# A change to a kernel

A Trainium2 kernel in raw Bass. Each change is traced through the code before it is run; then its result is given, and at the end why.

## The inputs

From the reference program:

~~~python
kernel_name = 'mk_conv_preact_d4_conv_nchw256_r4_29c0bb'
~~~

The reference program's inputs, by name, type and shape:

~~~text
x: float32 [16, 64, 16, 16]
L0_conv_od1_ca: float32 [16, 64]
L0_conv_od1_fs: float32 [64, 16]
L0_conv_od1_fc: float32 [64, 16]
L0_conv_od1_ff: float32 [64, 16]
L0_conv_od1_fw: float32 [64, 16]
L0_conv_od1_sp: float32 [1, 64, 3, 3]
L0_conv_od1_W: float32 [64, 64]
L0_conv_bn1_g: float32 [64]
L0_conv_bn1_b: float32 [64]
L0_conv_bn1_m: float32 [64]
L0_conv_bn1_v: float32 [64]
L0_conv_od2_ca: float32 [16, 64]
L0_conv_od2_fs: float32 [64, 16]
L0_conv_od2_fc: float32 [64, 16]
L0_conv_od2_ff: float32 [128, 16]
L0_conv_od2_fw: float32 [128, 16]
L0_conv_od2_sp: float32 [1, 64, 3, 3]
L0_conv_od2_W: float32 [128, 64]
L0_conv_bn2_g: float32 [128]
L0_conv_bn2_b: float32 [128]
L0_conv_bn2_m: float32 [128]
L0_conv_bn2_v: float32 [128]
L0_conv_proj_w: float32 [64, 128]
L0_conv_bn3_g: float32 [64]
L0_conv_bn3_b: float32 [64]
L0_conv_bn3_m: float32 [64]
L0_conv_bn3_v: float32 [64]
L0_conv_ca_w1: float32 [4, 64]
L0_conv_ca_w2: float32 [64, 4]
L0_conv_sa_w: float32 [1, 2, 7, 7]
L1_conv_Wk: float32 [64, 64]
L1_conv_bk: float32 [64]
L1_conv_Wq: float32 [64, 64]
L1_conv_bq: float32 [64]
L1_conv_Wv: float32 [64, 64]
L1_conv_bv: float32 [64]
L1_conv_Wr: float32 [64, 64]
L1_conv_br: float32 [64]
L1_conv_w_dw: float32 [64, 2]
L2_conv_W3: float32 [64, 64, 3, 3]
L2_conv_W1: float32 [64, 64]
L2_conv_b: float32 [64, 8]
L3_conv_w_qk: float32 [128, 64]
L3_conv_qk_g: float32 [128]
L3_conv_qk_b: float32 [128]
L3_conv_qk_m: float32 [128]
L3_conv_qk_v: float32 [128]
L3_conv_w_v: float32 [64, 64]
L3_conv_v_g: float32 [64]
L3_conv_v_b: float32 [64]
L3_conv_v_m: float32 [64]
L3_conv_v_v: float32 [64]
L3_conv_w_pe: float32 [64, 1, 5, 5]
L3_conv_pe_g: float32 [64]
L3_conv_pe_b: float32 [64]
L3_conv_pe_m: float32 [64]
L3_conv_pe_v: float32 [64]
L3_conv_w_proj: float32 [64, 64]
L3_conv_pr_g: float32 [64]
L3_conv_pr_b: float32 [64]
L3_conv_pr_m: float32 [64]
L3_conv_pr_v: float32 [64]
~~~

## The kernel

This version passes the check below. Parts that the changes do not touch are left out, as marked.

~~~python
from contextlib import ExitStack
import numpy as np
import concourse.bass as bass
from concourse import mybir
P = 128
C = 64
NB = 16
NP = NB // 2
W = 16
HW = W * W
CH = NP // 2
NG = NP // 2
GB = 2 * NG
NK = HW // P
# ... lines 15 to 19 left out
ROWS = (W + 2) * W
# ... lines 21 to 31 left out
BN1, BN2, BN3, BNQ, BNK, BNV, BNPE, BNPR = range(8)
PE_HALF = 8
NBN = 10
PARAM = [("g", NBN), ("b", NBN), ("m", NBN), ("v", NBN), ("bk", 1), ("br", 1), ("bv", 1), ("w0", 1), ("hb", 8), ("pe", 25), ("pe4", 10)]
def places(table):
    at, out = 0, {}
    for name, n in table:
        out[name] = (at, at + n)
        at += n
    return out, at
PE_ROWS = 4
# ... lines 43 to 56 stand in the diff
    return jj if s == 0 else 2 + 2 * jj + s - 1
CHAIN = ([("norm", 0)] + [(n, 0) for n in ("ctx", "gate", "taps", "conv", "spread")] + [("y1",)]
         + [(n, 1) for n in ("ctx", "gate", "taps", "conv", "spread")]
         + [("y2", 0), ("y3", 0), ("y2", 1), ("y3", 1), ("mlp1",), ("mlp2",), ("h4T", 0), ("h4T", 1), ("conv7",),
            ("add", 0), ("add", 1)]
         + [("norm", 1), ("in1", 0), ("in1", 1), ("pyramid",), ("levels", 0), ("levels", 1), ("levels_T", 0),
            ("levels_T", 1), ("scores1", 0), ("scores1", 1), ("mix", 0), ("mix", 1), ("out1", 0), ("out1", 1)]
         + [("norm", 2), ("het", 0), ("het", 1)])
LAG = 3
def pos_step(j):
    return 4 if j + 1 < CH else 2
SCHEDULE = []
for n in range(len(CHAIN) + LAG):
    if n < len(CHAIN):
        SCHEDULE.append((*CHAIN[n], 0))
    if n == CHAIN.index(("ctx", 1)):
# ... lines 73 to 75 left out
TAIL = [("y2", 0, 1), ("mlp1", 0), ("mlp2", 0), ("y2", 1, 1), ("h4T", 0, 0), ("y3", 0, 1), ("h4T", 1, 0), ("y3", 1, 1), ("conv7", 0),
        ("mlp1", 1), ("mlp2", 1), ("add", 0, 0), ("add", 1, 0), ("h4T", 0, 1), ("h4T", 1, 1), ("norm", 1, 0), ("in1", 0, 0),
        ("conv7", 1), ("in1", 1, 0), ("add", 0, 1), ("add", 1, 1), ("pyramid", 0), ("norm", 1, 1)]
# ... lines 79 to 82 left out
SCHEDULE += [("norm", 2, 0), ("het_x", 0, 0), ("het_x", 1, 0), ("mix", 0, 1), ("apply", 0), ("out1", 0, 1), ("mix", 1, 1),
             ("het", 0, 0, 0, 7), ("out1", 1, 1), ("het", 0, 0, 7, 9), ("het", 1, 0, 0, 3), ("norm", 2, 1), ("apply", 1),
             ("het", 1, 0, 3, 9), ("stats3", 0, 0),
             ("het_x", 0, 1), ("stats3", 1, 0), ("het", 0, 1, 0, 6), ("norm", 3, 0), ("het", 0, 1, 6, 9), ("het_x", 1, 1),
# ... lines 87 to 95 left out
def program(nc, x_in, const_in, weight_in, param_in, out):
# ... lines 97 to 99 left out
    X_AXIS = mybir.AxisListType.X
# ... lines 101 to 105 left out
    with ExitStack() as ctx:
        def sb(name, cols, dt=F32):
            return ctx.enter_context(nc.sbuf_tensor(name, [P, cols], dt))[:, :]
        def sem(name):
            return ctx.enter_context(nc.semaphore(name))
        psum = ctx.enter_context(nc.psum_tensor("psum", [P, 8 * 512], F32))
        def bank(n, a=0, b=512):
            return psum[:, n * 512 + a:n * 512 + b]
        X = sb("X", NP * HW).rearrange("p (t n) -> p t n", t=NP)
# ... lines 115 to 137 left out
        bn_s, bn_t, bn_ve = sm(NBN), sm(NBN), sm(NBN)
# ... lines 139 to 154 left out
        pe_w, pe4_w = sm(25), sm(10)
        km_s, km_t = sm(HG), sm(HG)
# ... lines 157 to 208 left out
        q3, k3 = (take(2 * 512).rearrange("p (s t m) -> p s t m", s=2, t=8) for _ in range(2))
        km = take(2 * 4 * 512).rearrange("p (s t h m) -> p s t h m", s=2, t=8, h=HG)
# ... lines 211 to 230 left out
        x_loaded = [sem(f"x_loaded{j}") for j in range(CH)]
# ... lines 232 to 245 left out
        S = {n: sem(n) for n in names}
# ... lines 247 to 269 left out
        where = {}
# ... lines 271 to 280 left out
        def _(pe):
# ... lines 282 to 285 left out
            def group_means(l, g, kind="small"):
                if l == 2 and g == 0:
                    kind = "bulk"
                n = claim(pe, ("gn", l, g), gn_coef[g], l + 1, kind)
                if l == 0 and g == 0:
                    pe.wait_ge(zeros_ready, 1)
                if g == 0:
                    keep_clock(n, (9, 4, 2, 0)[l])
                pe.wait_ge(gn_mv[g], NG * (l + 1))
                if l == 0:
                    pe.wait_ge(pairavg_loaded, 16)
                mm(bank(n, 0, 8), cst("pairavg"), mv[l][:, 4 * g:4 * g + 4, :].rearrange("p t s -> p (t s)"),
                   start=True, stop=True).then_inc(gn_avg[g], 1)
            conv_in = [(xn0, ctx1, xmean, "ca1", "gates1", 4), (h1, ctx2, hsum1, "ca2", "gates2", 6)]
            def context(i, g):
# ... lines 301 to 310 left out
            def gates(i, g):
# ... lines 312 to 323 left out
            def tap_sums(i, g):
# ... lines 325 to 337 left out
            def shift_taps(i, g):
# ... lines 339 to 361 left out
            def y1(g):
                for j in (2 * g, 2 * g + 1):
# ... lines 364 to 366 left out
                    for q in range(2):
                        t = 2 * j + q
                        last = mm(bank(n, q * HW, (q + 1) * HW), wd1[:, t, :], xn0[:, t, W:W + HW], start=True, stop=True)
# ... lines 370 to 447 left out
                            at = (q * NK + k) * 128
                            last = mm(bank(n, at, at + 128), xn1[:, t, k * 128:(k + 1) * 128], wt(w),
                                      start=True, stop=True)
                    last.then_inc(mm_sem, 1)
            def pyramid(g):
                pe.wait_ge(xT_ready, 2 * g + 2)
# ... lines 454 to 459 stand in the diff
                                      xT[:, k, 4 * g:4 * g + 4, :].rearrange("p t c -> p (t c)"),
                                      start=(k == 0), stop=(k == NK - 1))
                        last.then_inc(lT_mm, 1)
            def level_back(j, s):
                g = j // 2
                pe.wait_ge(lT_ready, (g * 2 + s) * NK)
                step = j * 2 + s - 1
                n = claim(pe, ("l", step), el_ready[g], 2 * level_step(j % 2, s) + 2)
# ... lines 468 to 472 left out
            def exp_T(j, s):
                g = j // 2
                step = level_step(j % 2, s)
                pe.wait_ge(el_ready[g], 2 * step + 2)
                n = claim(pe, ("elT", g, step), elT_ready[g], step + 1)
# ... lines 478 to 567 left out
            def het(jj, g, first, beyond):
                j = 2 * g + jj
                pe.wait_ge(xn_ready[g], 2 * NG + 2 * jj + 2)
                for tap in range(first, beyond):
                    dy, dx = divmod(tap, 3)
                    for b, p in QUADRANTS:
                        rows = slice(C * b, C * b + C)
                        last = mm(bank(where[("het", j, b)], 0, HW)[C * p:C * p + C, :], hetW[rows, tap, :],
                                  xn_pad[rows, 2 * j + p, dy:dy + W, dx:dx + W], start=False, stop=(tap == 8),
# ... lines 577 to 586 left out
            def keys_values3(j, kind):
                pe.wait_ge(xn_ready[j // 2], 3 * NG + 2 * (j % 2) + 2)
                at_k = claim(pe, ("k3", j), *((k3_ready, j) if j else (km_ready, HG)), "M")
# ... lines 590 to 606 left out
            def block3_pos(j, dx):
                if dx == 0:
# ... lines 609 to 611 left out
                for c in range(4):
                    last = mm(bank(n)[32 * c:32 * c + 32, :], w4[:, c % 2, dx, :],
                              v4[:, j % 2, c, :].rearrange("p (t y x) -> p t y x", t=2, y=20)[:, :, 0:W, dx:dx + W], start=(dx == 0), stop=(dx + 1 == columns(j)),
                              tile_position=(0, 32 * c))
                if dx + 1 == columns(j):
                    last.then_inc(pe_mm, 1)
            def scores3(t):
                j = t // 2
                if t % 2 == 0:
                    pe.wait_ge(q3_ready, j + 1)
                    pe.wait_ge(km_ready, HG * (j + 1))
                banks = [claim(pe, ("s", 4 * t + r), ssub_ready, 4 * t + r + 1, "S") for r in range(4)]
                for a2 in range(2):
                    for c in range(2):
                        a = 4 * (t % 2) + 2 * a2 + c
                        for r in range(4):
                            rows = slice(32 * r, 32 * r + 32)
                            last = mm(bank(banks[r], a2 * 256, a2 * 256 + 256)[64 * c:64 * c + 64, :],
                                      q3[rows, j % 2, a, :], km[rows, j % 2, a, :, :].rearrange("p h m -> p (h m)"),
# ... lines 631 to 662 left out
                    last = tr(bank(n, a2 * 128, a2 * 128 + 128), ob[:, t % 2, a2, :], ident)
                last.then_inc(oT_mm, 1)
            def out3(t, kind="M"):
                pe.wait_ge(opp_ready, t + 1)
                n = claim(pe, ("y3out", t), yout_ready, t + 1, kind)
                mm(bank(n, 0, HW), wt("pW"), opp[:, t % 2, :], start=True, stop=True).then_inc(y3out_mm, 1)
# ... lines 669 to 675 stand in the diff
                     "het": het, "start3": start3}
            for name, *at in SCHEDULE:
                if name in steps:
                    steps[name](*at)
            scores3(0)
            het(1, 1, 6, 9)
# ... lines 682 to 684 left out
            for w in range(NT):
# ... lines 686 to 691 left out
                if w == 2:
                    group_means(3, 1, "M")
# ... lines 694 to 699 left out
                if 1 <= j < CH - 1 and r8 == 2:
                    keys_values3(j + 1, "pos")
                if j + 1 < CH and r8 == 4:
                    queries3(j + 1)
                if r8 == 6 and j + 1 < CH:
# ... lines 705 to 720 left out
        def _(dve):
# ... lines 722 to 724 left out
            def step(ins):
# ... lines 726 to 732 left out
            def gn_stats(l, t, src_sem, value):
                dve.wait_ge(src_sem, value)
                v.bn_stats(stats[l][:, t, :], X[:, t, :]).then_inc(dve_small, 1)
# ... lines 736 to 742 left out
            def gn_variance(l, g):
# ... lines 744 to 748 left out
                step(v.tensor_tensor(gn_d[l][:, c], mv[l][:, c, 0], avg[:, :, 0], ALU.subtract))
                step(v.tensor_tensor(gn_d2[l][:, c], gn_d[l][:, c], gn_d[l][:, c], ALU.mult))
                v.scalar_tensor_tensor(out=gn_ve[l][:, c], in0=gn_d2[l][:, c], scalar=GN_EPS, in1=avg[:, :, 1],
                                       op0=ALU.add, op1=ALU.add).then_inc(gn_var[g], 1)
            def gn_coefs(l, g):
# ... lines 754 to 757 left out
                v.scalar_tensor_tensor(out=gn_nb[l][:, c], in0=avg[:, :, 0], scalar=-1.0, in1=gn_rs[l][:, c],
                                       op0=ALU.mult, op1=ALU.mult).then_inc(gn_coef[g], 1)
            def gn_apply(l, t, dst):
                dve.wait_ge(gn_coef[t // NG], l + 1)
                src = X[:, t, :]
                if len(dst.shape) == 3:
                    src = src.rearrange("p (y x) -> p y x", y=W)
                v.tensor_scalar(dst, src, gn_rs[l][:, t:t + 1], gn_nb[l][:, t:t + 1], ALU.mult, ALU.add)\
# ... lines 766 to 772 left out
            def norm(l, g):
                if l == 0:
# ... lines 775 to 777 left out
                    if g == 0:
                        dve.wait_ge(param_loaded, 16)
                        v.tensor_scalar(bn_ve, par("v"), 1e-5, None, ALU.add).then_inc(bn_ve_ready, 1)
# ... lines 781 to 783 left out
                    v.tensor_tensor(xmean[:, c], gn_d[0][:, c], gn_rs[0][:, c], ALU.mult).then_inc(xmean_ready, 1)
# ... lines 785 to 806 left out
            def context(i, g):
                dve.wait_ge(ctx_mm[i], g + 1)
                v.tensor_scalar((ctx1, ctx2)[i][:, NG * g:NG * (g + 1)], bank(where[("ctx", i, g)], 0, NG),
                                (1.0, 1.0 / HW)[i], 0.0, ALU.mult, ALU.max).then_inc(ctx_ready[i], 1)
            def gates(i, g):
                if i == 0 and g == 0:
# ... lines 813 to 815 left out
                    v.tensor_tensor(bn_t, par("b"), bn_t, ALU.subtract).then_inc(bn_ready, 1)
                    dve.wait_ge(bn_ready, 1)
                gate = (gate1, gate2)[i]
                c = slice(NG * g, NG * (g + 1))
                dve.wait_ge(gate_tanh[i], g + 1)
                v.tensor_scalar(gate[:, :, c], gate[:, :, c], 0.5, 0.5, ALU.mult, ALU.add).then_inc(gate_ready[i], 1)
# ... lines 822 to 835 left out
            def map_input(i, g):
                for j in (2 * g, 2 * g + 1):
                    c = slice(2 * j, 2 * j + 2)
                    dve.wait_ge(map_ready[i], 2 * j + 2)
                    if i == 0:
                        dve.wait_ge(y1_mm, j + 1)
                        v.scalar_tensor_tensor(out=xs0[:, c, :], in0=sp_map[0][:, c, :], scalar=1.0,
                                               in1=bank(where[("y1", j)]).rearrange("p (t n) -> p t n", t=2),
                                               op0=ALU.add, op1=ALU.mult).then_inc(xs_ready[0], 1)
                    else:
                        dve.wait_ge(h1_ready, 2 * j + 2)
                        v.scalar_tensor_tensor(out=hs1[:, c, :], in0=sp_map[1][:, c, :], scalar=1.0,
                                               in1=h1[:, c, W:W + HW], op0=ALU.add, op1=ALU.mult).then_inc(xs_ready[1], 1)
            def later_weights():
                dve.wait_ge(w_late, 16)
                dve.wait_ge(const_loaded, 16)
                v.tensor_tensor(w0br, par("w0"), par("br"), ALU.mult).then_inc(bias_ready, 1)
                for at, of in ((km_s, bn_s), (km_t, bn_t)):
                    v.tensor_scalar(at, cst("headmask"), of[:, BNK:BNK + 1], None, ALU.mult).then_inc(kms_ready, 1)
                v.tensor_reduce(hb_sum, par("hb"), X_AXIS, ALU.add).then_inc(bias_ready, 1)
                v.tensor_tensor(wr_s, wt("Wr"), wt("w0_row"), ALU.mult).then_inc(row_ready, 1)
# ... lines 857 to 861 left out
            def channel_mlp1(g):
                c = slice(NG * g, NG * (g + 1))
                dve.wait_ge(h3_ready, NG * (g + 1))
                v.tensor_scalar(pooled[:, 0, c], hsum3[:, c], 1.0 / HW, None, ALU.mult).then_inc(mean_ready, 1)
# ... lines 866 to 869 left out
                v.tensor_tensor(mlp_s[0:8, c], mlp_r[0:8, 0, c], mlp_r[0:8, 1, c], ALU.add).then_inc(mlp1_ready, 1)
            def channel_gate(g):
                dve.wait_ge(cag_tanh, g + 1)
                own = cag[:, NG * g:NG * (g + 1)]
                v.tensor_scalar(own, own, 0.5, 0.5, ALU.mult, ALU.add).then_inc(cag_ready, 1)
            def tokens4(jj, g):
                if g == 0:
                    dve.wait_ge(cag_ready, 1)
                    for t in (2 * jj, 2 * jj + 1):
                        v.tensor_scalar(h4[:, t, :], h3[:, t, :], cag[:, t:t + 1], None, ALU.mult).then_inc(h4_ready, 1)
# ... lines 880 to 892 left out
            def mean4(g):
                dve.wait_ge(sT_part, 4 * (g + 1))
                own_images = sT[:, 0, :, g, :, :].rearrange("p k q i -> p k (q i)")
                v.tensor_scalar(own_images, own_images, 1.0 / C, None, ALU.mult).then_inc(sT_ready, 1)
            def add0(jj, g):
# ... lines 898 to 901 left out
                gate = psum[:, at:at + 1024].rearrange("p (t n) -> p t n", t=2)[:, :, 0:HW]
# ... lines 903 to 912 left out
            def keys_max(j):
# ... lines 914 to 917 left out
                v.tensor_scalar(kbias[:, c], kmax[:, c], -1.0, par("bk"), ALU.mult, ALU.add).then_inc(kbias_ready, 1)
            def level_max(j, s):
# ... lines 920 to 927 left out
                step(v.tensor_reduce(lmax[s][:, c], src, X_AXIS, ALU.max))
                v.tensor_scalar(lbias[s][:, c], lmax[s][:, c], -1.0, None, ALU.mult).then_inc(lbias_ready[j // 2], 1)
            def tokens(j):
                c = slice(2 * j, 2 * j + 2)
                dve.wait_ge(qT_mm, j + 1)
                v.tensor_tensor(qT[:, c, :, :].rearrange("p t k c -> p (t k) c"),
                                bank(where[("qT", j)]).rearrange("p (t c) -> p t c", t=4),
                                wt("bq_row").unsqueeze(1).broadcast_to([P, 4, 128]), ALU.add).then_inc(ql_ready, 1)
# ... lines 936 to 941 left out
            def queries_norm(j):
                dve.wait_ge(qexp_ready, j + 1)
                c = slice(8 * j, 8 * j + 8)
                step(v.tensor_reduce(qsum[:, c], q_view(j), X_AXIS, ALU.add))
                v.reciprocal(qrec[:, c], qsum[:, c]).then_inc(qrec_ready, 1)
            def scores_in(t):
# ... lines 948 to 952 left out
                step(v.reciprocal(lrec[:, t, :], lsum[:, t, :]))
                dve.wait_ge(amax_ready, t + 1)
                v.scalar_tensor_tensor(out=abias[:, t, :], in0=amax[:, t, :], scalar=-1.0, in1=lrec[:, t, :],
                                       op0=ALU.mult, op1=ALU.mult).then_inc(arec_ready, 1)
            def mixing(j):
# ... lines 958 to 964 left out
                for t in ts:
                    at[t] = mark(v.tensor_scalar(mix[:, t, 0:C], att[:, t, 0, :], arec[:, t, 0:1], None, ALU.mult))
                for s in (1, 2):
                    for t in ts:
                        dve.wait_ge(dve_small, at[t])
                        at[t] = mark(v.scalar_tensor_tensor(out=mix[:, t, 0:C], in0=att[:, t, s, :],
                                                            scalar=arec[:, t, s:s + 1], in1=mix[:, t, 0:C],
                                                            op0=ALU.mult, op1=ALU.add))
                for t in ts:
                    dve.wait_ge(dve_small, at[t])
                    at[t] = mark(v.tensor_tensor(mix[:, t, 0:C], mix[:, t, 0:C], wt("w1_row")[:, 0:C], ALU.mult))
                dve.wait_ge(dve_small, krecs)
                for t in ts:
                    dve.wait_ge(cw_mm, t + 1)
                    dve.wait_ge(dve_small, at[t])
                    v.scalar_tensor_tensor(out=mix2[:, t, 0:C], in0=bank(where[("cw", t)], 0, C),
                                           scalar=krec[:, t:t + 1], in1=mix[:, t, 0:C],
                                           op0=ALU.mult, op1=ALU.add).then_inc(mix_ready, 1)
            def add_out1(t):
                dve.wait_ge(y1out_mm, t + 1)
                v.scalar_tensor_tensor(out=X[:, t, :], in0=bank(where[("y1out", t)], 0, HW), scalar=w0br,
                                       in1=X[:, t, :], op0=ALU.add, op1=ALU.add).then_inc(x_ready[1], 1)
# ... lines 987 to 1001 left out
            def mix1(jj, g):
                if jj == 0 and g == 0:
                    dve.wait_ge(bias_ready, 2)
                    dve.wait_ge(vb_mm, 1)
                    v.tensor_tensor(w0br, w0br, bank(where["vb"], 0, 1), ALU.add).then_inc(bias_ready, 1)
# ... lines 1007 to 1017 left out
                gn_aggr(3, g, jj)
            def stats3_in_order(jj, g):
                if (jj, g) != (0, 1):
                    stats3(jj, g)
            def start3():
                first_keys()
                stats3(0, 1)
# ... lines 1025 to 1036 stand in the diff
                v.tensor_tensor(acc[:, s:s + 2, :].rearrange("p s n -> p (s n)"), bank(where[("pe", j)]),
                                low[:, 2 * j:2 * j + 2, :].rearrange("p t n -> p (t n)"), ALU.add).then_inc(acc_ready, 1)
            def column_tap(j, q, dy):
                t = 2 * j + q
                if dy == 0:
# ... lines 1042 to 1048 stand in the diff
            def softmax_max(w):
                dve.wait_ge(s_mm, w + 1)
                src = bank(where[("s", w)]).rearrange("p (h m) -> p h m", h=HEADS)
                v.tensor_reduce(smax[:, w, :], src, X_AXIS, ALU.max).then_inc(smax_ready, 1)
            def softmax_in(w):
                src = bank(where[("s", w)]).rearrange("p (h m) -> p h m", h=HEADS)
                dve.wait_ge(smax_ready, w + 1)
                if w >= NE:
                    dve.wait_ge(e3_ready, w - NE + 1)
                v.tensor_tensor(s_sub[:, w % NE, :].rearrange("p (h m) -> p h m", h=HEADS), src,
                                smax[:, w, :].unsqueeze(2).broadcast_to([P, HEADS, AP_]), ALU.subtract)\
                    .then_inc(ssub_ready, 1)
            def normalise(t):
                dve.wait_ge(o_mm, 4 * (t + 1))
                if t >= 2:
                    dve.wait_ge(oT_mm, t - 1)
                src = bank(where[("o", t)], 0, AREA * 72).rearrange("p (g h e) -> p g h e", g=4, h=HEADS)
                v.reciprocal(orec[:, t, :, :], src[:, :, :, 8]).then_inc(orec_ready, 1)
                dve.wait_ge(orec_ready, t + 1)
                v.tensor_tensor(ob[:, t % 2, :, :].rearrange("p a (b h d) -> p (a b) h d", b=2, h=HEADS), src[:, :, :, 0:8],
                                orec[:, t, :, :].unsqueeze(3).broadcast_to([P, 4, HEADS, HD]), ALU.mult)\
                    .then_inc(ob_ready, 1)
# ... lines 1071 to 1077 stand in the diff
                    dve.wait_ge(y3out_mm, t - 1)
                v.scalar_tensor_tensor(out=opp[:, t % 2, :], in0=bank(where[("oT", t)], 0, HW), scalar=bn_t[:, BNPE:BNPE + 1],
                                       in1=acc[:, t % 4, :], op0=ALU.add, op1=ALU.add).then_inc(opp_ready, 1)
            def add_out3(t):
                dve.wait_ge(y3out_mm, t + 1)
                dve.wait_ge(xt_ready, t + 1)
                if t >= 4:
                    dve.wait_ge(stored[t % 4], 32 * (t // 4))
                v.scalar_tensor_tensor(out=yout[:, t % 4, :], in0=bank(where[("y3out", t)], 0, HW),
                                       scalar=bn_s[:, BNPR:BNPR + 1], in1=X[:, t, :], op0=ALU.mult, op1=ALU.add)\
                    .then_inc(yout_ready, 1)
            steps = {"norm": norm, "ctx": context, "gate": gates, "spread": map_input,
                     "later_weights": later_weights, "y3": pool_max, "mlp1": channel_mlp1, "mlp2": channel_gate, "h4T": tokens4,
                     "conv7": conv7, "add": add0, "in1": in1, "levels": levels1, "scores1": scores1, "mix": mix1,
                     "out1": out1, "apply": apply2, "stats3": stats3_in_order, "start3": start3}
            for name, *at in SCHEDULE:
                if name in steps:
                    steps[name](*at)
            for w in range(NT):
# ... lines 1097 to 1107 left out
                if w >= 8:
                    for q, dy in column_steps(w // 8 - 1).get(w % 8, ()):
                        column_tap(w // 8 - 1, q, dy)
# ... lines 1111 to 1129 left out
        def _(act):
            a = nc.scalar
            a.dma_start(X[:, 2:4, :], x_dram[:, 2:4, :]).then_inc(x_loaded[1], 16)
            def fill_values():
                act.wait_ge(zeros_ready, 1)
                a.activation(table_cell, zeros[:, 0:1], ACT.Silu)
                for g in range(2):
                    cells = va_half[g].rearrange("p t b h e -> p (t b h e)")
                    a.activation(cells, zeros[:, 0:1].broadcast_to([P, VA_COLS]), ACT.Copy).then_inc(values_filled, 1)
                act.wait_ge(values_filled, 2)
                for hh in range(2):
                    half = slice(64 * hh, 64 * hh + 64)
                    for g in range(2):
                        ones = va_half[g][half].rearrange("p t b (g h) e -> p (t b g) h e", h=2)
                        a.activation(ones[:, :, hh, 8], zeros[half, :], ACT.Copy, bias=1.0).then_inc(values_filled, 1)
            fill_values()
            def gates(i, g):
# ... lines 1147 to 1149 left out
                a.activation((gate1, gate2)[i][:, :, NG * g:NG * (g + 1)].rearrange("p (h k) t -> p h k t", h=2),
                             src[:, :, 0:n * NG].rearrange("p h (k t) -> p h k t", k=n), ACT.Tanh, scale=0.5)\
                    .then_inc(gate_tanh[i], 1)
            def taps_out(i, g):
                act.wait_ge(taps_mm[i], g + 1)
                a.activation(taps_x[i][g][:, :, 1:1 + W], bank(where[("taps", i, g)], 0, HW).rearrange("p (y x) -> p y x", y=W),
                             ACT.Copy).then_inc(taps_ready[i], 1)
            def input_gate(i, g):
                for t in range(NG * g, NG * (g + 1)):
                    act.wait_ge(map_mm[i], t + 1)
                    a.activation(sp_map[i][:, t, :], bank(where[("map", i, t)], 0, HW), ACT.Tanh,
                                 scale=0.5).then_inc(map_ready[i], 1)
            def silu1(g):
                act.wait_ge(dyn_ready[0], 3 * (g + 1))
                for t in range(NG * g, NG * (g + 1)):
                    act.wait_ge(xs_ready[0], t // 2 + 1)
                    a.activation(h1[:, t, W:W + HW], xs0[:, t, :], ACT.Silu,
                                 scale=sa1[:, 0, t:t + 1], bias=bn_t[:, BN1:BN1 + 1], accum_out=hsum1[:, t:t + 1])\
                        .then_inc(h1_ready, 1)
            def silu2(jj, g):
                act.wait_ge(dyn_ready[1], 3 * (g + 1))
                for t in (4 * g + 2 * jj, 4 * g + 2 * jj + 1):
                    for b in range(2):
                        act.wait_ge(y2_mm, 2 * t + b + 1)
                        a.activation(h2[:, t, b, :], bank(where[("y2", t, b)], 0, HW), ACT.Silu,
                                     scale=sa2[:, b, t:t + 1], bias=bn_t[:, BN2:BN2 + 1]).then_inc(h2_ready, 1)
            def silu3(jj, g):
                for t in (4 * g + 2 * jj, 4 * g + 2 * jj + 1):
                    act.wait_ge(y3_mm, t + 1)
                    a.activation(h3[:, t, :], bank(where[("y3", t)], 0, HW), ACT.Silu, scale=bn_s[:, BN3:BN3 + 1],
                                 bias=bn_t[:, BN3:BN3 + 1], accum_out=hsum3[:, t:t + 1]).then_inc(h3_ready, 1)
# ... lines 1181 to 1191 left out
            def second_scaled(jj, g):
                if g == 1:
                    act.wait_ge(cag_ready, 2)
                    for t in (NG + 2 * jj, NG + 2 * jj + 1):
                        a.activation(h4[:, t, :], h3[:, t, :], ACT.Copy, scale=cag[:, t:t + 1]).then_inc(h4_ready, 1)
# ... lines 1197 to 1200 left out
            def exp_keys(j):
                act.wait_ge(kbias_ready, j + 1)
                for q in range(2):
                    t = 2 * j + q
                    a.activation(ek[:, t, :], bank(where[("k", j)], q * HW, (q + 1) * HW), ACT.Exp,
                                 bias=kbias[:, t:t + 1], accum_out=ksum[:, t:t + 1]).then_inc(ek_ready, 1)
            def copy_T(key, mm_sem, step, j, dst, ready):
                act.wait_ge(mm_sem, step + 1)
                a.activation(dst[:, :, 2 * j:2 * j + 2, :].rearrange("p k t c -> p t k c"),
                             bank(where[(*key, step)]).rearrange("p (t k c) -> p t k c", t=2, k=NK), ACT.Copy)\
                    .then_inc(ready, 1)
            def exp_level(j, s):
# ... lines 1213 to 1215 left out
                for q in range(2):
# ... lines 1217 to 1221 left out
                    a.activation(e_l[s][:, t, :], src, ACT.Exp, bias=lbias[s][:, t:t + 1],
                                 accum_out=lsum[:, t, s:s + 1]).then_inc(el_ready[j // 2], 1)
            def pyramid_out(g):
                for s in (1, 2):
                    for jn in range(NK):
                        step = (g * 2 + s - 1) * NK + jn
                        act.wait_ge(lT_mm, step + 1)
                        a.activation(lT[s][:, jn, 4 * g:4 * g + 4, :], bank(where[("lT", step)]).rearrange("p (t c) -> p t c", t=4),
# ... lines 1230 to 1238 left out
            def channel_softmax(t):
                act.wait_ge(arec_ready, t + 1)
                for s in range(3):
                    last = a.activation(att[:, t, s, :], bank(where[("a", t)], s * C, (s + 1) * C), ACT.Exp, scale=lrec[:, t, s:s + 1],
                                        bias=abias[:, t, s:s + 1], accum_out=asum[:, t, s:s + 1])
                last.then_inc(att_ready, 1)
            def levels_out(j, l):
                g, step = j // 2, level_step(j % 2, l)
                copy_T(("elT", g), elT_mm[g], step, j, e_lT[l], elT_ready[g])
# ... lines 1248 to 1270 left out
            def block3_q(j):
# ... lines 1272 to 1274 left out
                a.activation(q3[:, j % 2, :, :].rearrange("p t m -> p (t m)"), bank(where[("q3", j)]), ACT.Identity,
                             scale=bn_s[:, BNQ:BNQ + 1], bias=bn_t[:, BNQ:BNQ + 1]).then_inc(q3_ready, 1)
            def block3_k(j):
                act.wait_ge(kv3_mm, j + 1)
                a.activation(k3[:, j % 2, :, :].rearrange("p t m -> p (t m)"), bank(where[("k3", j)]), ACT.Identity,
                             scale=bn_s[:, BNK:BNK + 1], bias=bn_t[:, BNK:BNK + 1]).then_inc(k3_ready, 1)
            def block3_v(j):
                act.wait_ge(kv3_mm, j + 1)
                a.activation(v_pad[:, 2 * j:2 * j + 2, 2:18, 2:18],
                             bank(where[("v3", j)]).rearrange("p (t y x) -> p t y x", t=2, y=W), ACT.Identity,
                             scale=bn_s[:, BNV:BNV + 1], bias=bn_t[:, BNV:BNV + 1]).then_inc(v3_ready, 1)
# ... lines 1286 to 1296 left out
            def masked_keys(j, h):
# ... lines 1298 to 1300 left out
                a.activation(km[:, j % 2, :, h, :], k3[:, j % 2, :, :],
                             ACT.Copy, scale=cst("headmask")[:, h:h + 1]).then_inc(km_ready, 1)
            def exp3(u):
                act.wait_ge(ssub_ready, u + 1)
                if u >= NE:
                    act.wait_ge(e3T_mm, u - NE + 1)
                a.activation(e3[:, u % NE, :], s_sub[:, u % NE, :], ACT.Exp, scale=HD ** -0.5).then_inc(e3_ready, 1)
            def probs_out(u):
                act.wait_ge(e3T_mm, u + 1)
# ... lines 1310 to 1318 stand in the diff
            for name, *at in SCHEDULE:
                if name in steps:
                    steps[name](*at)
            for w in range(NT + 2):
                j, r8 = divmod(w, 8)
                if w >= 2:
                    probs_out(w - 2)
                if r8 == 6 and j + 1 < CH:
# ... lines 1327 to 1332 left out
                if j + 1 < CH:
# ... lines 1334 to 1347 left out
        def _(pool):
            g_ = nc.gpsimd
            g_.memset(half_neg, -0.5).then_inc(half_ready, 1)
            def zero_pads(i):
                for g in range(2):
                    ts = slice(NG * g, NG * (g + 1))
                    rows = (xn0, h1)[i][:, ts, :].rearrange("p t (y x) -> p t y x", x=W)
                    g_.memset(rows[:, :, 0:W + 2:W + 1, :], 0.0).then_inc(pad_ready, 1)
                    g_.memset(wsps[i][:, ts, :, 6:32], 0.0).then_inc(pad_ready, 1)
                    g_.memset(taps_x[i][g][:, :, 0:W + 2:W + 1], 0.0).then_inc(pad_ready, 1)
            def zero_borders():
                g_.memset(sT.rearrange("p c k g q i -> p (c k g q i)"), 0.0).then_inc(zero_ready, 1)
                g_.memset(xn_pad[:, :, 0:18:17, :], 0.0).then_inc(zero_ready, 1)
                g_.memset(xn_pad[:, :, 1:17, 0:18:17], 0.0).then_inc(zero_ready, 1)
                for a in (0, 18):
                    g_.memset(v_pad[:, :, a:a + 2, :], 0.0).then_inc(zero3_ready, 1)
                    g_.memset(v_pad[:, :, 2:18, a:a + 2], 0.0).then_inc(zero3_ready, 1)
            def gn_power(l, g):
                pool.wait_ge(gn_var[g], l + 1)
                c = slice(4 * g, 4 * g + 4)
                g_.tensor_tensor(gn_rs[l][:, c], gn_ve[l][:, c], half_neg[:, 0:4], ALU.pow).then_inc(gn_pow[g], 1)
# ... lines 1369 to 1374 left out
            g_.tensor_tensor(bn_ve, bn_ve, half_neg, ALU.pow).then_inc(bn_pow_ready, 1)
            gn_power(0, 1)
            pool.wait_ge(bn_ready, 1)
            g_.tensor_scalar(pe_w, par("pe"), bn_s[:, BNPE:BNPE + 1], None, ALU.mult).then_inc(diag_ready, 1)
            pool.wait_ge(diag_ready, 1)
            pool.wait_ge(const_loaded, 16)
            for h in range(2):
                c = slice(5 * h, 5 * h + 5)
                g_.tensor_scalar(pe4_w[:, c], par("pe4")[:, c], bn_s[:, PE_HALF + h:PE_HALF + h + 1], None, ALU.mult)\
                    .then_inc(pe4_ready, 1)
                pool.wait_ge(pe4_ready, h + 1)
                g_.tensor_tensor(w4[:, h, :, :], cst("eye4").unsqueeze(1).broadcast_to([P, 5, 32]),
                                 pe4_w[:, c].unsqueeze(2).broadcast_to([P, 5, 32]), ALU.mult).then_inc(diag_ready, 1)
            def q_view(j):
                return qT[:, 2 * j:2 * j + 2, :, :].rearrange("p t k (b c) -> p (t k b) c", b=2)
            def in1(jj, g):
                j = 2 * g + jj
                pool.wait_ge(qmax_ready, j + 1)
                g_.tensor_tensor(q_view(j), q_view(j), qmax[:, 8 * j:8 * j + 8].unsqueeze(2).broadcast_to([P, 8, C]), ALU.subtract)\
                    .then_inc(qsub_ready, 1)
            def levels1(jj, g):
                j = 2 * g + jj
                pool.wait_ge(qrec_ready, j + 1)
                g_.tensor_tensor(q_view(j), q_view(j), qrec[:, 8 * j:8 * j + 8].unsqueeze(2).broadcast_to([P, 8, C]), ALU.mult)\
                    .then_inc(qsm_ready, 1)
            steps = {"in1": in1, "levels": levels1}
            for name, *at in SCHEDULE:
                if name in steps:
                    steps[name](*at)
                elif name == "norm" and at[0]:
                    gn_power(*at)
# ... lines 1406 to 1412 stand in the diff
                    pool.wait_ge(va_mm, j)
                g_.tensor_copy(v_flat.rearrange("p t (y x) -> p t y x", y=W), v_pad[:, 2 * j:2 * j + 2, 2:18, 2:18])\
                    .then_inc(flat_ready, 1)
            def lower_taps(j, first, beyond):
# ... lines 1417 to 1431 stand in the diff
            gn_power(3, 1)
            for j in range(CH):
# ... lines 1434 to 1440 stand in the diff
        def _(sp):
            def load_x(j):
                sp.dma_start(X[:, 2 * j:2 * j + 2, :], x_dram[:, 2 * j:2 * j + 2, :]).then_inc(x_loaded[j], 16)
            load_x(0)
            head = const_at["pairavg"][1]
            sp.dma_start(const[:, 0:head], const_in[:, 0:head]).then_inc(pairavg_loaded, 16)
# ... lines 1447 to 1453 left out
            def shifted_values(j):
# ... lines 1455 to 1457 left out
                for c in range(4):
                    for s in range(PE_ROWS):
# ... lines 1460 to 1465 left out
            for t in range(NP):
                if t % 2 == 0 and t // 2 + 3 < CH:
# ... lines 1468 to 1479 left out
def pack(table, parts):
    at, n = places(table)
    out = np.zeros((P, n), np.float32)
# ... lines 1483 to 1487 left out
def constants():
    i = np.arange(P)
    same_group = (i[:, None] // 2 == i[None] // 2) * 0.5
    y, x = np.divmod(np.arange(HW), W)
    def blur(ksize, sigma):
        a = np.arange(ksize, dtype=np.float64) - (ksize - 1) / 2.0
        g = np.exp(-a ** 2 / (2.0 * sigma ** 2))
        g = g / g.sum()
        k2 = (g[:, None] * g[None, :]).astype(np.float32).astype(np.float64)
        r = ksize // 2
        dy, dx = y[:, None] - y[None] + r, x[:, None] - x[None] + r
        inside = (dy >= 0) & (dy < ksize) & (dx >= 0) & (dx < ksize)
        return np.where(inside, k2[np.clip(dy, 0, ksize - 1), np.clip(dx, 0, ksize - 1)], 0.0)
    b1 = blur(3, 1.6)
    b2 = b1 @ blur(5, 1.6 * 2.0 ** (1.0 / 3.0))
    def chunks(m):
        return m.reshape(NK, P, -1).transpose(1, 0, 2).reshape(P, -1)
    spread = np.zeros((P, 2, 2, P))
    for jj in range(2):
        for h in range(2):
            for b in range(2):
                spread[32 * h + 2 * jj + b:P:C, jj, h, b * C:(b + 1) * C] = 1.0
    spsel = np.zeros((32, 3, P))
    for b in range(2):
        for dx in range(3):
            spsel[3 * b + dx, dx, b * C:(b + 1) * C] = 1.0
    const = pack(CONST, {
        "ident": np.eye(P), "pairavg": same_group,  "lap1": chunks(np.eye(HW) - b1), "lap2": chunks(b1 - b2),
        "headmask": (i[:, None] % 32 // HD == np.arange(4)[None]) * 1.0,
        "spread": spread.reshape(P, -1), "spsel": np.tile(spsel, (4, 1, 1)).reshape(P, -1), "eye4": np.concatenate([np.eye(32)] * 4)})
# ... lines 1518 to 1527 left out
def layout(i):
    def col(a):
        return np.tile(np.asarray(a).reshape(-1, 1), (P // np.asarray(a).size, 1))
    def row(a):
        return np.broadcast_to(np.tile(np.asarray(a), 2), (P, P))
    def by_row(w):
        return two(w[0].reshape(C, 9)).reshape(P, 2, 3, 3).transpose(0, 2, 1, 3).reshape(P, 18)
    o1, o2 = "L0_conv_od1_", "L0_conv_od2_"
    gates2 = [two(i[o2 + k].T) for k in ("fs", "fc")]
    for k in ("ff", "fw"):
        for b in range(2):
            g = np.zeros((32, P), np.float32)
# ... lines 1540 to 1598 left out
~~~

## The check

Each version is built for the chip and then run in the instruction-level simulator with its race detector on. The run must end, and the outputs must be finite and agree with the reference within bounds. A version can fail by a data race, a semaphore race, a deadlock, NaN or inf, wrong values, a read of memory that it has not written, or a refusal by the build. The simulator fills memory that was never written with NaN and refuses most reads of bytes that still belong to an earlier tile. The race detector takes semaphore waits and drains, with what follows from them, as order. Queue order serves between TensorE's matmuls and transposes, except in the row-tile case below; on another engine it does not order a compute instruction's write after an earlier compute instruction's read, whatever the distance. It also counts as data races, when nothing orders them, two engines on one PSUM bank and 32-partition quadrant, reads included; two matmuls from different row tiles of one tiling mode into one bank and quadrant; and two Pool instructions in which different Q7 cores both read or both write the same 16 partitions, the cores being counted from each operand's start partition. A wait on an engine's compute instruction covers its earlier compute instructions. Most reads of SBUF or PSUM bytes last written under another tensor's name are refused, padding included.

## Change 1, to the kernel above

~~~diff
--- before.py
+++ after.py
@@ -43,14 +43,18 @@
 PADS = 6
 HG = 4
 QUADRANTS = [(b, p) for b in range(2) for p in range(2)]
-DVE_TAPS = [(dy, dx) for dy in range(PE_ROWS, 5) for dx in range(5)]
-ND = len(DVE_TAPS)
+COLUMN = 3
+LOWER_TAPS = [(dy, dx) for dy in range(PE_ROWS, 5) for dx in range(5)] + [(dy, 4) for dy in range(COLUMN, PE_ROWS)]
+def lower_count(j):
+    return len(LOWER_TAPS) if j + 1 < CH else 5
+def lower_base(j):
+    return sum(lower_count(i) for i in range(j))
 def columns(j):
     return 4 if j + 1 < CH else 5
 def column_steps(j):
     if j + 2 < CH:
-        return {2: [(0, 0)], 3: [(0, 1), (1, 0)], 4: [(0, 2)], 5: [(0, 3)], 7: [(1, 1), (1, 2), (1, 3)]}
-    return {2 + dy: [(0, dy), (1, dy)] for dy in range(4)}
+        return {2: [(0, 0)], 3: [(0, 1), (1, 0)], 4: [(0, 2)], 7: [(1, 1), (1, 2)]}
+    return {2 + dy: [(0, dy), (1, dy)] for dy in range(COLUMN)}
 def column_place(j, q, dy):
     return [tap for n in sorted(column_steps(j)) for tap in column_steps(j)[n]].index((q, dy))
 def level_step(jj, s):
@@ -454,6 +458,8 @@
                 for s in (1, 2):
                     for jn in range(NK):
                         step = (g * 2 + s - 1) * NK + jn
+                        if step == 3:
+                            group_means(1, 1)
                         n = claim(pe, ("lT", step), lT_ready, step + 1)
                         for k in range(NK):
                             last = mm(bank(n), lap[s][:, k, jn * 128:(jn + 1) * 128],
@@ -669,7 +675,10 @@
             def start3():
                 keys_values3(0, "v0")
                 queries3(0, "pos")
-            steps = {"norm": group_means, "ctx": context, "gate": gates, "taps": tap_sums, "conv": shift_taps,
+            def means(l, g):
+                if (l, g) != (1, 1):
+                    group_means(l, g)
+            steps = {"norm": means, "ctx": context, "gate": gates, "taps": tap_sums, "conv": shift_taps,
                      "y1": y1, "y2": y2, "y3": y3, "mlp1": channel_mlp1,
                      "mlp2": channel_mlp2, "h4T": tokens4, "conv7": conv7, "add": add0, "in1": in1, "pyramid": pyramid,
                      "levels": levels1, "levels_T": levels_T, "scores1": scores1, "mix": mix1, "out1": out1, "het_x": het_x,
@@ -1025,12 +1034,12 @@
             def first_keys():
                 dve.wait_ge(kms_ready, 2)
                 dve.wait_ge(kv3_mm, 1)
-                for h in range(HG):
+                for h in range(HG - 1):
                     v.tensor_scalar(km[:, 0, :, h, :], bank(where[("k3", 0)]).rearrange("p (t m) -> p t m", t=8),
                                     km_s[:, h:h + 1], km_t[:, h:h + 1], ALU.mult, ALU.add).then_inc(km_ready, 1)
             def positions(j):
                 dve.wait_ge(pe_mm, j + 1)
-                dve.wait_ge(low_ready, (ND - 1) * (j + 1))
+                dve.wait_ge(low_ready, lower_base(j + 1) - (j + 1))
                 if j >= 2:
                     dve.wait_ge(opp_ready, 2 * j - 2)
                 s = 2 * (j % 2)
@@ -1042,7 +1051,7 @@
                     dve.wait_ge(diag_ready, 1)
                     dve.wait_ge(acc_ready, j + 1)
                 else:
-                    dve.wait_ge(acc_step, 8 * j + column_place(j, q, dy - 1) + 1)
+                    dve.wait_ge(acc_step, 2 * COLUMN * j + column_place(j, q, dy - 1) + 1)
                 a = acc[:, t % 4, :].rearrange("p (y x) -> p y x", y=W)
                 v.scalar_tensor_tensor(out=a, in0=v_pad[:, t, dy:dy + W, 4:4 + W], scalar=pe_w[:, 5 * dy + 4:5 * dy + 5],
                                        in1=a, op0=ALU.mult, op1=ALU.add).then_inc(acc_step, 1)
@@ -1071,7 +1080,7 @@
             def add_pos(t):
                 dve.wait_ge(oT_mm, t + 1)
                 if t // 2 + 1 < CH:
-                    dve.wait_ge(acc_step, 8 * (t // 2) + column_place(t // 2, t % 2, 3) + 1)
+                    dve.wait_ge(acc_step, 2 * COLUMN * (t // 2) + column_place(t // 2, t % 2, COLUMN - 1) + 1)
                 else:
                     dve.wait_ge(acc_ready, CH)
                 if t >= 2:
@@ -1310,9 +1319,15 @@
                 if u >= NE:
                     act.wait_ge(o_mm, u - NE + 1)
                 a.activation(e3T[:, u % NE, :], bank(where[("e3T", u)]), ACT.Copy).then_inc(e3T_ready, 1)
+            def last_first_keys():
+                act.wait_ge(kms_ready, 2)
+                h = HG - 1
+                a.activation(km[:, 0, :, h, :], bank(where[("k3", 0)]).rearrange("p (t m) -> p t m", t=8), ACT.Identity,
+                             scale=km_s[:, h:h + 1], bias=km_t[:, h:h + 1]).then_inc(km_ready, 1)
             def start3():
                 block3_v(0)
                 block3_q(0)
+                last_first_keys()
             steps = {"gate": gates, "taps": taps_out, "conv": input_gate, "y1": silu1, "y2": silu2, "y3": silu3,
                      "mlp2": channel_gate, "h4T": second_scaled, "conv7": spatial_gate, "in1": in1, "pyramid": pyramid_out,
                      "levels": levels1, "levels_T": levels_T, "scores1": scores1, "stats3": het_out, "start3": start3}
@@ -1406,7 +1421,7 @@
             pool.wait_ge(diag_ready, 3)
             def shifted_input(t):
                 pool.wait_ge(xn_ready[t // NG], 3 * NG + t % NG + 1)
-                g_.tensor_scalar(X[:, t, :], X[:, t, :], bn_t[:, BNPR:BNPR + 1], None, ALU.add).then_inc(xt_ready, 1)
+                g_.tensor_tensor(X[:, t, :], X[:, t, :], bn_t[:, BNPR:BNPR + 1].broadcast_to([P, HW]), ALU.add).then_inc(xt_ready, 1)
             def values_flat(j):
                 pool.wait_ge(v3_ready, j + 1)
                 if j:
@@ -1417,15 +1432,17 @@
                 pair = slice(2 * j, 2 * j + 2)
                 total = low[:, pair, :].rearrange("p t (y x) -> p t y x", y=W)
                 for i in range(first, beyond):
-                    dy, dx = DVE_TAPS[i]
+                    dy, dx = LOWER_TAPS[i]
                     win = v_pad[:, pair, dy:dy + W, dx:dx + W]
                     part = low_part[:, i % 2, :, :].rearrange("p t (y x) -> p t y x", y=W)
-                    w_i = pe_w[:, 5 * PE_ROWS + i:5 * PE_ROWS + i + 1]
-                    g_.tensor_scalar(total if i == 0 else part, win, w_i, None, ALU.mult).then_inc(low_product, 1)
+                    if i == 1 and j:
+                        pool.wait_ge(low_ready, lower_base(j) - j)
+                    w_i = pe_w[:, 5 * dy + dx:5 * dy + dx + 1].unsqueeze(2).unsqueeze(3).broadcast_to([P, 2, W, W])
+                    g_.tensor_tensor(total if i == 0 else part, win, w_i, ALU.mult).then_inc(low_product, 1)
                     if i:
-                        pool.wait_ge(low_product, ND * j + i + 1)
+                        pool.wait_ge(low_product, lower_base(j) + i + 1)
                         if i > 1:
-                            pool.wait_ge(low_ready, (ND - 1) * j + i - 1)
+                            pool.wait_ge(low_ready, lower_base(j) - j + i - 1)
                         g_.tensor_tensor(total, total, part, ALU.add).then_inc(low_ready, 1)
             values_flat(0)
             lower_taps(0, 0, 2)
@@ -1434,7 +1451,7 @@
                 lower_taps(j, 2 if j == 0 else 0, 3)
                 if j + 1 < CH:
                     values_flat(j + 1)
-                lower_taps(j, 3, ND)
+                lower_taps(j, 3, lower_count(j))
                 shifted_input(2 * j)
                 shifted_input(2 * j + 1)
         @block.sync
~~~

### Trace

1. The hunks in order.
   - Constants: `DVE_TAPS`/`ND` become `LOWER_TAPS`, `lower_count`, `lower_base`, with `COLUMN = 3`; `column_steps` loses dy = 3.
   - PE `pyramid`: `group_means(1, 1)` is emitted at `step == 3`. PE `steps`: `means` skips (1, 1).
   - DVE `first_keys`: `range(HG - 1)`, so three writes of `km` instead of four. `positions`: new target for `low_ready`.
   - DVE `column_tap` and `add_pos`: new targets for `acc_step`.
   - ACT: `last_first_keys` reads the PSUM bank of `("k3", 0)`, writes `km[:, 0, :, 3, :]` and increments `km_ready`.
   - Pool `shifted_input`: `tensor_tensor` with a broadcast `bn_t` column. Pool `lower_taps`: `tensor_tensor` with a broadcast weight, new targets and one new wait. Pool loop end: `lower_count(j)`.

2. Does every tap still get counted once? CH = 4. For j = 0, 1, 2, PE takes `columns(j)` = 4 columns over rows 0 to 3, which is 16 taps. DVE takes (0,4), (1,4), (2,4). Pool takes (4,0) to (4,4) and (3,4), six in all. The sum is 16 + 3 + 6 = 25. For j = 3, PE takes 5 columns and 4 rows, 20 taps, and Pool takes 5; the sum is 25. No tap is lost or doubled.

3. `acc_step` values. For j = 0 and 1 the order is (0,0), (0,1), (1,0), (0,2), (1,1), (1,2), places 0 to 5. The base is `2 * COLUMN * j` = 0, 6, 12, and six taps are issued per j. For j = 2 the order is (0,0), (1,0), (0,1), (1,1), (0,2), (1,2). `column_tap(0, 1, 1)` waits for 0 + 2 + 1 = 3, which is the increment of (1,0). `add_pos(1)` waits for 0 + 5 + 1 = 6, and `add_pos(0)` for 4, the increment of (0,2). `add_pos(4)` waits for 12 + 4 + 1 = 17. All increments come from DVE in its own order. The counts agree.

4. Pool counters. `lower_base` is 0, 6, 12, 18, and 23 for the end. Products per j are 6, 6, 6, 5; adds are 5, 5, 5, 4. For j = 0, i = 1 waits `low_product` ≥ 2. For j = 1, i = 1 waits `low_product` ≥ 8, and i = 2 waits `low_ready` ≥ 6 - 1 + 1 = 6, the first add of that pair. For j = 3, i = 4 waits `low_product` ≥ 23 and `low_ready` ≥ 18 - 3 + 3 = 18, and its add makes 19. `positions(3)` waits for 23 - 4 = 19, and `positions(0)` for 6 - 1 = 5. These match.

5. Could a new product overwrite a `low_part` slot that an add still reads? The last tap of j = 0 is i = 5, slot 1. The next product into slot 1 is i = 1 of j = 1. The line `if i == 1 and j: pool.wait_ge(low_ready, lower_base(j) - j)` waits for 5, every add of j = 0. Slot 0 at i = 2 comes later still. Within one j, the product of i = 3 goes into slot 1 after i = 2 has waited for the first add. For i = 0 the target is `low[:, pair]`, a fresh pair each time. That holds.

6. Pool operands. `pe_w[:, c:c+1]` becomes [P, 1, 1, 1] and is broadcast to [P, 2, W, W], matching `win` and `part`. Index 5 * 3 + 4 = 19 lies in 25 columns. `bn_t[:, BNPR:BNPR + 1]` broadcast to [P, HW] matches `X[:, t, :]`. All are in SBUF, all at 128 partitions, and `mult` and `add` are ordinary. `pe_w` is written before `diag_ready` and Pool waits on `diag_ready` ≥ 3. The products are the same numbers as with the scalar form.

7. The moved `group_means(1, 1)`. With g = 0 the steps run 0 to 3, so the call falls before the claim of ("lT", 3); with g = 1 the steps are 4 to 7, so it is emitted once. Its wait `gn_mv[1] >= 4` (for l = 1: `NG * 2` = 8) depends on the additions of group 1, which `TAIL` places before `("pyramid", 0)`. DVE has no "pyramid" entry, so it needs nothing of step 3 to reach that point. ACT drains ("lT", 0..2) on its own. The body of `claim` is left out, so the bank rotation cannot be followed; the printed lines show no cycle.

8. `km_ready` now has two incrementing engines: three from DVE and one from ACT for j = 0. The printed waits are for `HG * (j + 1)`, first 4, and the claim of ("k3", 0) is released at `(km_ready, HG)` = 4. Reaching 4 needs all three DVE writes and the ACT write unless a j = 1 `masked_keys` could substitute; that one needs the result of PE `keys_values3` for j = 1, which PE issues only behind the wait of `scores3(0)` for `km_ready` ≥ 4. The targets on view mean the full set.

9. Operands of the ACT instruction: `km_s` and `km_t` columns are [P, 1] in SBUF, the input is fp32 PSUM, and the output goes to SBUF. Scale and bias as pointer operands are allowed by ScalarE. `act.wait_ge(kms_ready, 2)` covers both. The data in the bank exists: `block3_v(0)` on the same queue has waited `kv3_mm` ≥ 1, the same value DVE uses. The affine result equals that of the removed DVE trip.

10. Who else touches that bank at that time? DVE `first_keys` waits `kms_ready` ≥ 2 and `kv3_mm` ≥ 1, then issues three `tensor_scalar` reads of `bank(where[("k3", 0)])`, all 512 columns, all 128 partitions. ACT reads the same full bank. Does anything order ACT after DVE's third read? `last_first_keys` has one wait, `kms_ready` ≥ 2, met much earlier in `later_weights`. The ACT instructions before it are `block3_v(0)`, on `kv3_mm`, and `block3_q(0)`, whose wait lines are left out but which reads the result of PE `queries3(0, "pos")`.

11. Could that PE route carry the order? PE emits `keys_values3(0, "v0")` and then `queries3(0, "pos")`. For PE to be behind DVE's three reads it would have to wait, directly or through another engine that had waited, on `km_ready` ≥ 3 or on a later DVE increment. A wait on the k3 bank's own release, 4, would need the ACT instruction that stands behind `block3_q(0)` and would be a deadlock instead. k3 is of kind "M" and q3 of kind "pos". An older "pos" occupant is released by earlier work, before `start3` on DVE. No printed line puts `first_keys` in that path.

12. The reverse order, DVE after ACT: `first_keys` waits on nothing that ACT increments after `last_first_keys`. So both engines start from `kv3_mm` = 1 and read one bank in all four quadrants with no semaphore between them. The Trainium skill's PSUM page says a ScalarE read together with a VectorE read on one bank and quadrant raises `PSUM_COLLISION`, and the check counts reads too. The pair was not there before: all four reads were on DVE.

13. Weighing. Counts, taps, slots and shapes hold. The fault is the unordered read of the ("k3", 0) bank by ACT beside the three DVE reads; it is fixed by missing waits and does not depend on timing. A deadlock through the omitted `claim` or a clash in the arena that holds `km` remains possible but is unsupported by printed lines. The forecast is a PSUM bank conflict between DVE and ACT, reported as a data race.

Verdict before the run: it fails with a data race (chance of passing: 8 in 100).

### Result

The version failed with a data race.

~~~text
PsumBankConflict: PSUM bank conflict (core 0): Activation READ(psum) and the earlier DVE READ(psum) both use PSUM bank 5, partitions 0-31, and nothing orders them: the earlier instruction is DVE instruction #342 and engine Activation is only synchronized with DVE instructions through #337.
Prior Instruction I-2709 : DVE TensorScalarPtr out=[dt.float32@region_set+4224:[[33300, 128], [256, 8], [1, 64]]] in=[dt.float32@psum_set+2560:[[4096, 128], [1, 512]], dt.float32@small_set+840:[[1200, 128], [1, 1]], dt.float32@small_set+844:[[1200, 128], [1, 1]]] op0=AluOpType.mult reverse0=False op1=AluOpType.add reverse1=False apply_transpose=False is_tensor_scalar_addr=False is_scalar_tensor_tensor=False is_tensor_tensor_scan=False negate_second_output=False  update:S[km_ready]++1
Current Instruction I-3376 : ACT Activation wait:S[kms_ready]>=2 out=[dt.float32@region_set+4288:[[33300, 128], [256, 8], [1, 64]]] in=[dt.float32@psum_set+2560:[[4096, 128], [1, 512]], dt.float32@small_set+845:[[1200, 128], [1, 1]], dt.float32@small_set+841:[[1200, 128], [1, 1]], 0] func=ActivationFunctionType.Identity  update:S[km_ready]++1
~~~

## Trying a fix

Steps 10 to 12 found it: I-3376 waits only for `kms_ready`>=2, synchronized through DVE #337, while I-2709, DVE #342, reads the same bank 5. `last_first_keys` must wait for the three DVE increments of `km_ready`; HG - 1 is that count.

~~~diff
--- before.py
+++ after.py
@@ -1322,4 +1322,5 @@
             def last_first_keys():
                 act.wait_ge(kms_ready, 2)
+                act.wait_ge(km_ready, HG - 1)
                 h = HG - 1
                 a.activation(km[:, 0, :, h, :], bank(where[("k3", 0)]).rearrange("p (t m) -> p t m", t=8), ACT.Identity,
~~~

Three counts can come only from `first_keys`, since ACT's own increments of `km_ready` follow this wait in its queue. ACT's read then follows all DVE reads, and the release at 4 covers both engines. The new risk is a deadlock, if DVE needed a later ACT result before `first_keys`; the printed waits show none. Faults in left-out lines that the first stop hid remain possible, but the traced counts agree. Chance of passing: 88 in 100.

The patched version passed the check.

The run confirms that the wait closes the race and shows no deadlock; the patched version was not run on a chip. The patch cures the fault by putting the two engines' reads of the bank in an order. It gives up the overlap of ACT's read with the three DVE reads, and keeps the rest of the change. A wait for `km_ready` ≥ 1 in `first_keys`, before its loop, would order the reads the other way; it was not tried.

## Why change 1 failed

The deciding rule is that two engines may not access one PSUM bank and quadrant unordered, reads included; the check and the PSUM page both say so. Before the change all four reads stood on DVE, so no second engine read the bank beside them.

A chip is at risk too: the page measured ScalarE and VectorE reads together raising `PSUM_COLLISION`, mostly with wrong data. The overlap on a chip was not run.

The trace in hindsight. The forecast was right, and for the real cause. Steps 10 and 12 decided it. The message confirms step 10's third DVE read: the two outputs lie one head, 64 elements, apart.

One false value, in step 7: "`gn_mv[1] >= 4`". The code waits for `NG * (l + 1)`, which is 4 × 2 = 8, as the same sentence's bracket then says.

Step 11 rested on the left-out waits of `block3_q` and on the left-out `claim`; the message settles that no order came by that route. Step 7 also leaned on `claim`. The patched version keeps the moved `group_means(1, 1)`, the new tap counts, the Pool broadcasts and the ACT write of `km`, so the deadlock and arena doubts of step 13 do not appear there in the simulator.

To carry over. When one of several accesses to one PSUM bank and quadrant moves to another engine, look for an order, from waits or drains and what follows from them, between it and the accesses left behind: a shared wait on the producing matmul orders neither reader against the other.
